# A change to a kernel

A Trainium2 kernel in raw Bass for eight cores. Each change is traced through the code before it is run; then its result is given, and at the end why.

## The inputs

From the reference program:

~~~python
kernel_name = 'mk_macaron_d1_jaxref_1024_676659'
def setup_inputs(seed: int = 0):
    np.random.seed(seed)
    _w = jnp.asarray
    def _L0_attn_setup():
        import jax, jax.numpy as jnp
        import numpy as np
        D_MODEL = 1024
        N_HEADS = 16
        HEAD_DIM = D_MODEL // N_HEADS
        WINDOW = 64
        HALF = WINDOW // 2
        CHUNK = WINDOW
        B, S = (4, 4096)
        key = jax.random.key(seed)
        ks = jax.random.split(key, 6)
        s = 0.02
        D = D_MODEL
        return {'x': jax.random.normal(ks[0], (B, S, D), jnp.float32), 'Wq': jax.random.normal(ks[1], (D, D), jnp.float32) * s, 'bq': jnp.zeros((D,), jnp.float32), 'Wk': jax.random.normal(ks[2], (D, D), jnp.float32) * s, 'bk': jnp.zeros((D,), jnp.float32), 'Wv': jax.random.normal(ks[3], (D, D), jnp.float32) * s, 'bv': jnp.zeros((D,), jnp.float32), 'Wo': jax.random.normal(ks[4], (D, D), jnp.float32) * s, 'bo': jnp.zeros((D,), jnp.float32)}
    _L0_attn_in = _L0_attn_setup()
    def _L0_ffn_setup():
        import jax, jax.numpy as jnp
        import numpy as np
        B, L, D = (2, 2048, 1024)
        E = 15
        H = D * 1
        K = 3
        T = 1.0
        key = jax.random.key(seed)
        ks = jax.random.split(key, 12)
        s = 0.02
        return {'x': jax.random.normal(ks[0], (B, L, D), dtype=jnp.float32), 'router_W': jax.random.normal(ks[1], (D, E), dtype=jnp.float32) * s, 'router_b': jnp.zeros((E,), dtype=jnp.float32), 'sW1': jax.random.normal(ks[2], (D, H), dtype=jnp.float32) * s, 'sb1': jnp.zeros((H,), dtype=jnp.float32), 'sW2': jax.random.normal(ks[3], (H, D), dtype=jnp.float32) * s, 'sb2': jnp.zeros((D,), dtype=jnp.float32), 'eW1': jax.random.normal(ks[4], (E, D, H), dtype=jnp.float32) * s, 'eb1': jnp.zeros((E, H), dtype=jnp.float32), 'eW2': jax.random.normal(ks[5], (E, H, D), dtype=jnp.float32) * s, 'eb2': jnp.zeros((E, D), dtype=jnp.float32)}
    _L0_ffn_in = _L0_ffn_setup()
    _d = {
        "L0_attn_x": _L0_attn_in["x"],
        "L0_attn_Wq": _L0_attn_in["Wq"],
        "L0_attn_bq": _L0_attn_in["bq"],
        "L0_attn_Wk": _L0_attn_in["Wk"],
        "L0_attn_bk": _L0_attn_in["bk"],
        "L0_attn_Wv": _L0_attn_in["Wv"],
        "L0_attn_bv": _L0_attn_in["bv"],
        "L0_attn_Wo": _L0_attn_in["Wo"],
        "L0_attn_bo": _L0_attn_in["bo"],
        "L0_ffn_router_W": _L0_ffn_in["router_W"],
        "L0_ffn_router_b": _L0_ffn_in["router_b"],
        "L0_ffn_sW1": _L0_ffn_in["sW1"],
        "L0_ffn_sb1": _L0_ffn_in["sb1"],
        "L0_ffn_sW2": _L0_ffn_in["sW2"],
        "L0_ffn_sb2": _L0_ffn_in["sb2"],
        "L0_ffn_eW1": _L0_ffn_in["eW1"],
        "L0_ffn_eb1": _L0_ffn_in["eb1"],
        "L0_ffn_eW2": _L0_ffn_in["eW2"],
        "L0_ffn_eb2": _L0_ffn_in["eb2"],
    }
    _x0 = _d["L0_attn_x"]
    _d["L0_attn_x"] = jax.random.normal(jax.random.fold_in(jax.random.key(seed), 1), (1, 16384, 1024), dtype=_x0.dtype)
    del _x0
    return _d
~~~

## The kernel

This version passes the check below. Parts that the changes do not touch are left out, as marked.

~~~python
import numpy as np
from contextlib import ExitStack
import concourse.bass as bass
import concourse.mybir as mybir
from concourse.bass_utils import run_bass_kernel_spmd
F32 = mybir.dt.float32
BF16 = mybir.dt.bfloat16
I32 = mybir.dt.int32
U32 = mybir.dt.uint32
AF = mybir.ActivationFunctionType
ALU = mybir.AluOpType
AX = mybir.AxisListType
P = 128
D = 1024
DC = 8
TOWN = 2048
HALO = 32
TX = TOWN + 2 * HALO
NE = 15
NH = 16
HD = 64
# ... lines 22 to 25 left out
SEQ = 16384
FAR = 1048576.0
CAP1, CAP3 = 512, 640
# ... lines 29 to 35 stand in the diff
class Sig:
    def __init__(self, es, nc, name, book):
        self.h = es.enter_context(nc.semaphore(name))
        self.n = 0
        self.book = book.setdefault(name, {})
    def up(self, key, by=1):
        self.n += by
        self.book[key] = self.n
        return self.h, by
# ... lines 45 to 48 left out
    def again(self, by=1):
        return self.h, by
    def at(self, key):
        return self.h, self.book.get(key, 1)
# ... lines 53 to 57 left out
    def at(self, off, shape, dt):
        self.k += 1
        return self.nc.alloc_sbuf_tensor_at(f"m{self.k}", shape, dt, offset=off).ap()
    def take(self, shape, dt):
        sz = 1
        for d in shape[1:]:
            sz *= d
        sz *= 2 if dt == BF16 else 4
        o = self.off
        self.off = (o + sz + 31) // 32 * 32
        return self.at(o, shape, dt)
def emit(nc, book):
# ... lines 70 to 91 left out
    zd3 = nc.dram_tensor("zd3", [TOWN + 1, D], BF16).ap()
    wb = nc.dram_tensor("wb", [NE + 1, 2, P, DC * D], BF16).ap()
    Yd1 = nc.dram_tensor("Yd1", [NB1 * P, D], F32).ap()
    Yd3 = nc.dram_tensor("Yd3", [NB3 * P, D], F32).ap()
    es = ExitStack()
    with es:
        def sig(name):
            return Sig(es, nc, name, book)
        A0 = 16512
        mem = Mem(nc, A0)
        R = mem.take([P, 17, D], F32)
# ... lines 103 to 105 left out
        zT = mem.take([P, DC, TX], BF16)
        XB0 = mem.off
        xb = [mem.take([P, D], BF16) for _ in range(4)]
# ... lines 109 to 111 left out
        H = mem.take([P, DC, 512], BF16)
        YS0 = mem.off
        Ys = [mem.take([P, D], F32) for _ in range(2)]
# ... lines 115 to 127 left out
        idx = mem.take([P, NBX], U32)
        flag = mem.take([P, 1], I32)
# ... lines 130 to 135 stand in the diff
        basE = mem.take([P, NE], F32)
        den = mem.take([P, 17], F32)
# ... lines 138 to 141 left out
        XB5 = R[:, 16, 0:512].bitcast(BF16)
        XT5 = R[:, 16, 512:1024].bitcast(BF16).rearrange("p (c t) -> p c t", t=P)
# ... lines 144 to 179 left out
        bank = [es.enter_context(nc.psum_tensor(f"bk{i}", [P, 512], F32)).ap() for i in range(8)]
        bankh = [b.bitcast(BF16) for b in bank]
# ... lines 182 to 189 left out
        swst = [sig(f"shared_w_written{m}") for m in range(2)]
        mvr = sig("ln_var_ready")
# ... lines 192 to 198 stand in the diff
        lga = sig("logits_less_max")
        lge = sig("logits_exp")
        pfx = sig("prefix_ready")
        posd = sig("pos_done")
# ... lines 203 to 205 left out
        idr = sig("idx_ready")
# ... lines 207 to 211 left out
        gx = [sig(f"rows_gathered{i}") for i in range(5)]
        yst = [sig(f"y_stored{i}") for i in range(2)]
# ... lines 214 to 253 left out
        def load_wb(sy, tag):
            u = units[tag]
            _, e, m = tag
            if e == "s":
                sy.wait_ge(*swst[m - 1].at("end"))
                e = NE
            else:
                sy.wait_ge(*cvt[e].at("end"))
            if u - 4 in last_user:
                s, key = last_user[u - 4]
                sy.wait_ge(*s.at(key))
            sy.dma_start(ring[:, u % 4].rearrange("p c n -> p (c n)"), wb[e, m - 1]
                         ).then_inc(*wh[u % 4].up(u, 16))
        def keep_shared(sy, m):
            u = units[("p1", "s", m)]
            sy.wait_ge(*wl[u % 4].at(u))
            sy.dma_start(wb[NE, m - 1], ring[:, u % 4].rearrange("p c n -> p (c n)")
                         ).then_inc(*swst[m - 1].up("end", 16))
        def issue_w(g, tag, src):
# ... lines 273 to 276 left out
                s, key = last_user[u - 4]
                g.wait_ge(*s.at(key))
# ... lines 279 to 284 stand in the diff
                return 512 * g, w
            sh = (ps, "s")
            ge = early[-1]
            last_user[units[sh + (1,)]] = (m1d, (ps, "s", ge, 7))
            last_user[units[sh + (2,)]] = (m2d, (ps, "s", ge, len(groups[ge]) - 1, 1))
            lastsub = {}
            for i, (r, b0, nb) in enumerate(subs):
# ... lines 292 to 296 left out
            tseq, hseq, yseq = {}, {}, {}
            seq = []
            ng = len(groups)
            pieces = []
            for g in early:
                pieces += [("s1", g, dh) for dh in range(8)]
                pieces += [("s2", g, b, n) for b in range(len(groups[g])) for n in range(2)]
            def piece(turned):
                if pieces and groups[pieces[0][1]][-1] <= turned:
                    seq.append(pieces.pop(0))
# ... lines 307 to 318 stand in the diff
            for r in range(NRA):
                seq.append(("ra", r))
                piece(nch)
            seq.append(("pos", 0))
            piece(nch)
            for r in range(NRB):
                seq.append(("rb", r))
                piece(nch)
# ... lines 327 to 359 left out
            xg = xb + [XB5]
# ... lines 361 to 394 left out
            for i in range(nsub):
                for b in range(subs[i][2]):
# ... lines 397 to 403 left out
            ybank = bank[4:7]
            def flat(t):
# ... lines 406 to 411 stand in the diff
                    pe.wait_ge(*tev.at((ps, tseq[("gt", i, b)])))
                pe_need_w(pe, (ps, subs[i][0], 1))
                wt = wslot((ps, subs[i][0], 1))
                for dh in range(8):
                    n = hseq[("m1", i, dh)]
                    if n >= 2:
                        pe.wait_ge(*hr.at((ps, n - 2)))
                    for c in range(DC):
                        mm = pe.matmul(bank[2 + n % 2][:, 0:w], wt[:, c, dh * P:(dh + 1) * P],
                                       XT[:, c, 0:w] if subs[i][2] == 4 else XT5[:, c, :],
                                       start=(c == 0), stop=(c == DC - 1))
                    mm.then_inc(*(m1d.again() if again else m1d.up((ps, i, dh))))
            def mm2(pe, i, blocks, again=False):
                wt = wslot((ps, subs[i][0], 2))
# ... lines 426 to 428 left out
                for b in blocks:
                    for n in range(2):
# ... lines 431 to 433 left out
                        for c in range(DC):
                            mm = pe.matmul(ybank[q % 3], H[:, c, b * P:b * P + P],
                                           wt[:, c, 512 * n:512 * n + 512],
                                           start=(c == 0), stop=(c == DC - 1))
                        mm.then_inc(*(m2d.again() if again else m2d.up((ps, i, b, n))))
            def pe_prog(pe):
                cnt = pe.alloc_register(f"rows_of_expert_{ps}")
                for it in seq:
                    k = it[0]
                    if k == "t":
                        j = it[1]
                        n = tseq[it]
                        if j == 0 and load_x:
                            pe.wait_ge(*ld.at("end"))
                        pe.wait_ge(*zr.at((ps, j)))
                        if n >= 2:
# ... lines 450 to 456 stand in the diff
                        j = it[1]
                        pe.wait_ge(*tev.at((ps, tseq[("t", j)])))
                        for c in range(DC):
                            mm = pe.matmul(lgb[0:cn[j], j, :], zT[:, c, j * P:j * P + cn[j]], rWb[:, c, :],
                                           start=(c == 0), stop=(c == DC - 1))
                        mm.then_inc(*lgd.up((ps, j)))
                    elif k == "pos":
# ... lines 464 to 467 left out
                    elif k == "ivp":
# ... lines 469 to 472 left out
                        for q in range(TOPK):
                            mm = pe.matmul(invb, Ab[j % 2][:, q, :],
                                           Bb[j % 2][:, q].rearrange("p a b -> p (a b)"),
                                           start=(j == 0 and q == 0), stop=(j == nch - 1 and q == TOPK - 1))
                        mm.then_inc(*abd.up((ps, j)))
                    elif k == "s1":
                        _, g, dh = it
                        n = hseq[it]
                        c0, w = gcols(g)
                        if dh == 0:
                            for j in groups[g]:
                                pe.wait_ge(*tev.at((ps, tseq[("t", j)])))
                            pe_need_w(pe, sh + (1,))
                        if n >= 2:
                            pe.wait_ge(*hr.at((ps, n - 2)))
                        wt = wslot(sh + (1,))
                        for c in range(DC):
                            mm = pe.matmul(bank[2 + n % 2][:, 0:w], wt[:, c, dh * P:(dh + 1) * P],
                                           zT[:, c, c0:c0 + w], start=(c == 0), stop=(c == DC - 1))
                        mm.then_inc(*m1d.up((ps, "s", g, dh)))
                    elif k == "m1":
                        i = it[1]
                        r, _, nb = subs[i]
                        if not split:
                            mm1(pe, i, nb)
                        elif nb == 4:
                            if i == 0:
                                pe.wait_ge(*idr.at(ps))
                            pe.reg_load(cnt, nint[0:1, r:r + 1])
                            with pe.If_lt(cnt, 3 * P + 1):
                                mm1(pe, i, 3)
                            with pe.Else():
                                mm1(pe, i, 4, True)
                        else:
                            pe.wait_ge(*tev.at((ps, tseq[("gt", i, 0)])))
                            with pe.If_lt(cnt, 4 * P + 1):
                                skipped(pe).then_inc(*m1d.up_all([(ps, i, dh) for dh in range(8)]))
                            with pe.Else():
                                mm1(pe, i, 1, True)
                    elif k == "s2":
                        _, g, b, n = it
                        q = yseq[it]
                        w = cn[groups[g][b]]
# ... lines 516 to 521 left out
                        for c in range(DC):
                            mm = pe.matmul(ybank[q % 3][0:w, :], H[:, c, b * P:b * P + w],
                                           wt[:, c, 512 * n:512 * n + 512], start=(c == 0), stop=(c == DC - 1))
                        mm.then_inc(*m2d.up((ps, "s", g, b, n)))
                    elif k == "m2":
                        _, i, b = it
                        if not split or (subs[i][2] == 4 and b < 3):
                            mm2(pe, i, [b])
                        else:
                            with pe.If_lt(cnt, (3 * P if subs[i][2] == 4 else 4 * P) + 1):
                                skipped(pe).then_inc(*m2d.up_all([(ps, i, b, n) for n in range(2)]))
                            with pe.Else():
                                mm2(pe, i, [b], True)
                    elif k == "gt":
                        _, i, b = it
                        n = tseq[it]
                        h = home(i, b)
                        pe.wait_ge(*gx[h].at((ps, i)))
                        if n >= 2:
                            pe.wait_ge(*tev.at((ps, n - 2)))
                        pt = bankh[n % 2].rearrange("p (c t) -> p c t", t=P)
                        for c in range(DC):
                            mm = pe.transpose(pt[:, c, :], xg[h][:, c * P:(c + 1) * P], ident)
                        mm.then_inc(*tdn.up((ps, n)))
                    elif k == "bt":
                        j = it[1]
                        n = tseq[("bi", j)]
                        pe.wait_ge(*cwr.at(ps))
                        if n >= 2:
                            pe.wait_ge(*tev.at((ps, n - 2)))
                        pe.transpose(bankh[n % 2][0:16, 0:P], cwb[:, j, :], ident).then_inc(*tdn.up((ps, n)))
                    elif k == "bi":
                        j = it[1]
                        pe.wait_ge(*tev.at((ps, tseq[it])))
                        for h2 in range(2):
                            q = yseq[("bi", j, h2)]
                            if q >= 3:
                                pe.wait_ge(*yev.at((ps, q - 3)))
                            pe.matmul(ybank[q % 3][0:cn[j], :], cwT[:, j % 2, 0:cn[j]],
                                      biasT[0:16, 512 * h2:512 * h2 + 512],
                                      start=True, stop=True).then_inc(*m2d.up((ps, "bi", j, h2)))
            def relu1(s, i, again=False):
                w = P * subs[i][2]
                for dh in range(8):
                    n = hseq[("m1", i, dh)]
                    s.wait_ge(*m1d.at((ps, i, dh)))
                    s.activation(H[:, dh, 0:w], bank[2 + n % 2][:, 0:w], AF.Relu,
                                 bias=eb1c[:, dh, subs[i][0]:subs[i][0] + 1]
                                 ).then_inc(*(hr.again() if again else hr.up((ps, n))))
            def act_prog(s):
                cnt = s.alloc_register(f"rows_of_expert_act_{ps}")
                if load_x:
                    for g in range(4):
                        s.dma_start(R[:, 4 * g:4 * g + 4, :],
                                    x[512 * g:512 * g + 512, :].rearrange("(j p) d -> p j d", p=P)
                                    ).then_inc(*xs[g].up("x", 16))
                    s.dma_start(R[0:2 * HALO, 16, :], x[TOWN:TX, :]).then_inc(*xs[4].up("x", 16))
                for it in seq:
                    k = it[0]
                    if k == "st":
# ... lines 582 to 602 stand in the diff
                        pt = bankh[n % 2].rearrange("p (c t) -> p c t", t=P)
                        s.copy(zT[:, :, j * P:j * P + cn[j]], pt[:, :, 0:cn[j]]).then_inc(*tev.up((ps, n)))
# ... lines 605 to 608 left out
                    elif k == "s1":
# ... lines 610 to 613 left out
                        s.activation(H[:, dh, 0:w], bank[2 + n % 2][:, 0:w], AF.Relu,
                                     bias=sb1c[:, dh:dh + 1]).then_inc(*hr.up((ps, n)))
                    elif k == "m1":
# ... lines 617 to 621 left out
                        else:
                            with s.If_lt(cnt, 4 * P + 1):
                                s.wait_ge(*m1d.at((ps, i, 7)))
                                s.nop().then_inc(*hr.up_all([(ps, hseq[("m1", i, dh)]) for dh in range(8)]))
                            with s.Else():
                                relu1(s, i, True)
                    elif k == "gt":
                        _, i, b = it
                        n = tseq[it]
                        s.wait_ge(*tdn.at((ps, n)))
                        if i == 0:
                            s.wait_ge(*idr.at(ps))
                        pt = bankh[n % 2].rearrange("p (c t) -> p c t", t=P)
                        s.copy(xt(i, b), pt).then_inc(*tev.up((ps, n)))
                    elif k == "bt":
                        j = it[1]
                        n = tseq[("bi", j)]
                        s.wait_ge(*tdn.at((ps, n)))
                        if j >= 2:
                            s.wait_ge(*m2d.at((ps, "bi", j - 2, 1)))
                        s.copy(cwT[:, j % 2, :], bankh[n % 2][0:16, 0:P]).then_inc(*tev.up((ps, n)))
            def dve_prog(v):
                def bce(t):
                    return t.unsqueeze(2).broadcast_to((P, nch, NE))
                if load_x:
# ... lines 647 to 662 left out
                    v.nop().then_inc(*cs.up("split"))
                for it in seq:
                    k = it[0]
                    if k == "st":
# ... lines 667 to 691 stand in the diff
                        for j in range(nch):
                            v.wait_ge(*lgd.at((ps, j)))
# ... lines 694 to 704 left out
                    elif k == "ra" and it[1] == 1:
# ... lines 706 to 713 left out
                        v.nop().then_inc(*lga.up(ps))
# ... lines 715 to 728 left out
                    elif k == "ra" and it[1] == 3:
# ... lines 730 to 747 left out
                        v.nop().then_inc(*pfx.up(ps))
# ... lines 749 to 760 left out
                    elif k == "rb" and it[1] == 0:
# ... lines 762 to 778 left out
                        v.nop().then_inc(*posr.up(ps))
# ... lines 780 to 804 left out
                    elif k == "ivd":
# ... lines 806 to 821 left out
                        v.nop().then_inc(*abr.up((ps, j)))
                    elif k == "idx":
# ... lines 824 to 830 left out
                        v.nop().then_inc(*idr.up(ps))
                    elif k == "cw":
# ... lines 833 to 845 left out
                        v.nop().then_inc(*cwr.up(ps))
# ... lines 847 to 855 left out
                    elif k == "m2":
                        _, i, b = it
                        yb = ybn[(i, b)]
                        if yb >= 2:
                            v.wait_ge(*yst[yb % 2].at((ps, yb - 2)))
# ... lines 861 to 874 left out
            def sp_prog(sy):
                if load_x:
                    sy.dma_start(Ys[1][0:1, :], bv).then_inc(*ldh.up("bv", 16))
                    sy.dma_start(Ys[1][1:2, :], bo).then_inc(*ldh.up("bo", 16))
                    sy.dma_start(cf, cft).then_inc(*ldh.up("cf", 16))
                    sy.dma_start(colc, colb).then_inc(*ldh.up("colc", 16))
                    sy.dma_start(rbb, rbias.partition_broadcast(P)).then_inc(*ldh.up("rbb", 16))
                    sy.dma_start(eb1c, eb1.rearrange("p (c e) -> p c e", e=NE)).then_inc(*ldh.up("end", 16))
                    sy.wait_ge(*cs.at("split"))
                    hz = Ys[0][0:1, 0:512].bitcast(BF16)
                    sy.dma_start(zd1[0:1, :], hz).then_inc(*ld2.up("z1", 16))
                    sy.dma_start(zd3[0:1, :], hz).then_inc(*ld2.up("z3", 16))
                    for row, home in ((0, 64), (1, 32)):
                        for q in range(3):
                            sy.dma_start(biasT[home + q:home + q + 1, :],
                                         XT[row:row + 1, 2 * q:2 * q + 2, :].rearrange("p a b -> p (a b)")
                                         ).then_inc(*ld2.up("end", 16))
# ... lines 892 to 931 stand in the diff
                    g.dma_start(maskb, masks).then_inc(*ld.up("mask", 16))
                    g.dma_start(biasT[0:NE, :], eb2).then_inc(*ld.up("eb2", 16))
                    g.dma_start(biasT[NE:NE + 1, :], sb2).then_inc(*ld.up("end", 16))
                for n, (tag, W) in enumerate(first_w):
# ... lines 936 to 941 stand in the diff
                gather(0)
                if load_x:
# ... lines 944 to 947 left out
                for i in range(nsub):
                    r = subs[i][0]
                    first, last = i == 0 or subs[i - 1][0] != r, lastsub[r] == i
                    if first and r + 1 < NE and (load_x or r + 1 in DIRECT):
# ... lines 952 to 966 left out
            with nc.If(fv > 0):
                with nc.Block(no_gpsimd_drain=True) as blk:
# ... lines 969 to 980 left out
                    def _(pe):
                        n = q = 0
                        for e in range(NE):
                            pe.wait_ge(*fbw.at((ps, e)))
                            for gi in range(ng):
                                c0, w = gcols(gi)
                                for dh in range(8):
                                    if n >= 2:
                                        pe.wait_ge(*fbh.at((ps, n - 2)))
                                    for c in range(DC):
                                        mm = pe.matmul(bank[2 + n % 2][:, 0:w],
                                                       ring[:, 2, c, dh * P:(dh + 1) * P],
                                                       zT[:, c, c0:c0 + w], start=(c == 0), stop=(c == DC - 1))
                                    mm.then_inc(*fbm1.up((ps, n)))
                                    n += 1
                                pe.wait_ge(*fbh.at((ps, n - 1)))
                                for b, j in enumerate(groups[gi]):
                                    for h2 in range(2):
                                        if q >= 3:
                                            pe.wait_ge(*fbr.at((ps, q - 3)))
                                        for c in range(DC):
                                            mm = pe.matmul(ybank[q % 3][0:cn[j], :], H[:, c, b * P:b * P + cn[j]],
                                                           ring[:, 3, c, 512 * h2:512 * h2 + 512], start=(c == 0), stop=(c == DC - 1))
                                        mm.then_inc(*fbm2.up((ps, e, j, h2)))
                                        q += 1
                    @blk.scalar
                    def _(s):
                        n = 0
                        for e in range(NE):
                            for gi in range(ng):
                                w = gcols(gi)[1]
                                for dh in range(8):
                                    s.wait_ge(*fbm1.at((ps, n)))
                                    s.activation(H[:, dh, 0:w], bank[2 + n % 2][:, 0:w], AF.Relu,
                                                 bias=eb1c[:, dh, e:e + 1]).then_inc(*fbh.up((ps, n)))
# ... lines 1016 to 1030 left out
        def attention(first_w, next_wb):
# ... lines 1032 to 1114 left out
            cvs = [("cv", e, m, c) for e in CONV_A for m in range(2) for c in (0, 2, 4, 6)]
            for s in range(8):
# ... lines 1117 to 1123 stand in the diff
                        b = 2 * s + 4 + i // 2
                        if b <= 15 or (b == 16):
                            fa += vitem(b)[i % 2:i % 2 + 1]
                    else:
                        if s + 2 <= 8:
                            fb += kitem(s + 2)[2 * (i - 4):2 * (i - 4) + 2]
# ... lines 1130 to 1141 stand in the diff
                        js = (2 * s + 8, 2 * s + 9)
                        if i < 6:
# ... lines 1144 to 1189 left out
            def pe_prog(pe):
                for it in seq:
                    k = it[0]
                    if k == "t2":
# ... lines 1194 to 1197 left out
                        for c in range(DC):
                            mm = pe.transpose(bk[:, c, 0:w], zs[j % 2][0:w, c * P:(c + 1) * P], ident[0:w, 0:w])
                        mm.then_inc(*fld.up(it))
                    elif k in ("K", "Q"):
# ... lines 1202 to 1209 left out
                        for c in range(DC):
                            mm = pe.matmul(bk[:, 0:w], wt[:, c, do * P:(do + 1) * P],
                                           zTg[g % 2][:, c, c0:c0 + w], start=(c == 0), stop=(c == DC - 1))
                        mm.then_inc(*fld.up(it))
# ... lines 1214 to 1238 left out
                    elif k == "sc":
# ... lines 1240 to 1263 left out
                        mm.then_inc(*scd.up(u))
                    elif k == "tr":
# ... lines 1266 to 1274 left out
                        mm.then_inc(*ptd.up(u))
                    elif k == "av":
# ... lines 1277 to 1284 left out
                        for part in range(2):
                            kn = P if part == 0 else 64
                            for e in (0, 2, 1, 3):
                                h = 4 * hq + e // 2 + 2 * (e % 2)
                                r0 = HD * (h % 2)
                                mm = pe.matmul(pc[r0:r0 + HD, e % 2, :],
# ... lines 1291 to 1293 left out
                        mm.then_inc(*avd.up(u))
            def act_prog(s):
                for it in seq:
                    k = it[0]
                    if k == "s2a":
# ... lines 1299 to 1302 left out
                        s.activation(rstd[0:w, a:b], mv[0:w, a:b, 1], AF.Sqrt,
                                     bias=epsc[0:w, :]).then_inc(*sdr.up(("a", js)))
                    elif k == "z2":
                        j = it[1]
                        w = P if j < 16 else 64
                        s.wait_ge(*nrr.at(("a", j)))
# ... lines 1309 to 1311 left out
                        s.activation(zs[j % 2][0:w, :], R[0:w, j, :], AF.Identity, bias=nmr[0:w, j:j + 1],
                                     scale=rstd[0:w, j:j + 1]).then_inc(*zr.up(("a", j)))
# ... lines 1314 to 1339 left out
                    elif k == "K":
# ... lines 1341 to 1345 left out
                        s.activation(KT[g % 3][:, do, 0:w], bank[6 + fseq[it] % 2][:, 0:w], AF.Identity,
                                     bias=bkc[:, do:do + 1]).then_inc(*fla.up(it))
                    elif k == "Q":
# ... lines 1349 to 1352 left out
                        s.activation(QT[g % 2][:, do, :], bank[6 + fseq[it] % 2][:, 0:256], AF.Identity,
                                     bias=bqc[:, do:do + 1], scale=0.125).then_inc(*fla.up(it))
# ... lines 1355 to 1366 left out
                    elif k == "tr":
# ... lines 1368 to 1371 left out
                        pt = bankh[4].rearrange("p (a h t) -> p a h t", a=2, t=P)
                        s.copy(PT[u % 2][:, 0], pt[:, 0])
                        s.copy(PT[u % 2][0:64, 1], pt[0:64, 1]).then_inc(*ptr.up(u))
# ... lines 1375 to 1383 left out
            def dve_prog(v):
                for it in seq:
                    k = it[0]
                    if k == "ca":
# ... lines 1388 to 1394 left out
                        v.nop().then_inc(*cmb.up(("a", (j, q))))
                    elif k == "s2a":
# ... lines 1397 to 1399 left out
                        for n, j in enumerate(js):
                            v.bn_stats(st6[0:w, n, 0, :], R[0:w, j, 0:512])
                            v.bn_stats(st6[0:w, n, 1, :], R[0:w, j, 512:1024])
                        v.drain()
                        for n, j in enumerate(js):
# ... lines 1405 to 1410 stand in the diff
                        a, b = js[0], js[-1] + 1
                        v.wait_ge(*sdr.at(("a", js)))
                        v.reciprocal(rstd[0:w, a:b], rstd[0:w, a:b])
                        v.drain()
                        v.scalar_tensor_tensor(out=nmr[0:w, a:b], in0=mv[0:w, a:b, 0], scalar=-1.0,
                                               in1=rstd[0:w, a:b],
                                               op0=ALU.mult, op1=ALU.mult)
                        v.drain()
                        ins = v.nop()
                        for j in js[:1]:
                            ins.then_inc(*nrr.up(("a", j)))
# ... lines 1422 to 1437 left out
                    elif k == "sc":
# ... lines 1439 to 1442 left out
                        for half in range(2):
                            ins = v.tensor_reduce(out=nmx[u % 2][:, 2 * half:2 * half + 2],
                                                  in_=sbk(u)[half][:, 0:384].rearrange("p (a b) -> p a b", b=192),
                                                  axis=AX.X, op=ALU.max, negate=True)
# ... lines 1447 to 1451 left out
            def pool_prog(g):
                for it in seq:
# ... lines 1454 to 1458 left out
                    elif k == "cg":
# ... lines 1460 to 1467 left out
                        g.indirect_dma_start(Yg[bf][0:w, :], None, Yd1, bass.IndirectOffsetOnAxis(
                            ap=Sc[0:w, q, j:j + 1], axis=0)).then_inc(*gy[bf].up(("a", (j, q)), 16))
# ... lines 1470 to 1484 left out
        def tail(groups, late):
# ... lines 1486 to 1517 left out
            def pe_prog(pe):
                for it in seq:
                    if it[0] == "sm1":
                        g = it[1]
                        for dh in range(8):
# ... lines 1523 to 1531 left out
                            mm.then_inc(*m1d.up(("t", n)))
                    elif it[0] == "sm2":
                        g = it[1]
                        pe.wait_ge(*hr.at(("t", hs[(g, 7)])))
                        for b in range(4):
                            for n in range(2):
# ... lines 1538 to 1547 left out
                                mm.then_inc(*m2d.up(("t", q)))
            def act_prog(s):
                for it in seq:
                    if it[0] == "sm1":
                        g = it[1]
                        for dh in range(8):
                            n = hs[(g, dh)]
                            s.wait_ge(*m1d.at(("t", n)))
                            s.activation(H[:, dh, :], bank[2 + n % 2], AF.Relu,
                                         bias=sb1c[:, dh:dh + 1]).then_inc(*hr.up(("t", n)))
            def dve_prog(v):
                for it in seq:
                    if it[0] == "c":
                        j = it[1]
                        for q in range(TOPK):
# ... lines 1563 to 1567 left out
                            v.nop().then_inc(*cmb.up(("t", n)))
# ... lines 1569 to 1623 left out
        groups, _ = ffn("p3", 16, [0, 1], CAP3, zd3, Yd3, NB3, subs3, False,
                        [], CONV_3, [], True)
        tail(groups, [2, 3])
def build_program():
    book = {}
# ... lines 1629 to 1706 left out
    return np.ascontiguousarray(np.concatenate(parts, axis=0)).reshape(1, SEQ, D).astype(np.float32)
~~~

## The check

Each version is built for the chip and then run in the instruction-level simulator with its race detector on. The run must end, and the outputs must be finite and agree with the reference within bounds. A version can fail by a data race, a semaphore race, a deadlock, NaN or inf, wrong values, a read of memory that it has not written, or a refusal by the build. The simulator fills memory that was never written with NaN and refuses most reads of bytes that still belong to an earlier tile.

## Change 1, to the kernel above

~~~diff
--- before.py
+++ after.py
@@ -29,7 +29,8 @@
 NB1, NB3 = NE * CAP1 // P, NE * CAP3 // P
 NBX = 80
 NRA, NRB, RA_EXP = 5, 3, 1
-CONV_1, CONV_A, CONV_3, DIRECT = (12, 13), (0, 1, 2, 3, 5, 6, 7, 8), (10, 11), (4, 9, 14)
+ST_A = 14
+CONV_1, CONV_A, CONV_3, DIRECT = (12, 13), (0, 1, 2, 3, 5, 6, 7, 9), (10,), (4, 8, 11, 14)
 C_ID, C_UP, C_IO, C_ON = 0, 128, 256, 384
 F_IO, F_VAL, F_INV, F_PIX, F_EPS = 0, 15, 32, 49, 50
 NCF = 52
@@ -130,6 +131,7 @@
         nint = mem.take([P, NE], I32)
         st6 = mem.take([P, 4, 2, 6], F32)
         mv = mem.take([P, 17, 2], F32)
+        mv3 = mem.take([P, 17, 2], F32)
         rstd = mem.take([P, 17], F32)
         nmr = mem.take([P, 17], F32)
         nbc = mem.take([P, NE], F32)
@@ -192,7 +194,7 @@
         sdr = sig("ln_std_ready")
         nrr = sig("ln_scale_ready")
         zr = sig("z_ready")
-        zst = [sig(f"z_stored{i}") for i in range(4)]
+        zst = [sig(f"z_stored{i}") for i in range(6)]
         tdn = sig("transposed")
         tev = sig("transposed_out")
         lgd = sig("logits_done")
@@ -279,6 +281,9 @@
             g.dma_start(ring[:, u % 4], src.rearrange("(c p) n -> p c n", p=P)).then_inc(*wl[u % 4].up(u, 16))
         def ffn(ps, nch, early, cap, zd, Yd, nblk, subs, load_x, first_w, converted, next_w, split):
             groups = [list(range(4 * q, min(4 * q + 4, nch))) for q in range((nch + 3) // 4)]
+            zb = xb if load_x else xb + [XB5, XT5.rearrange("p c t -> p (c t)")]
+            nz = len(zb)
+            mvp = mv if load_x else mv3
             cn = [P if j < 16 else 2 * HALO for j in range(17)]
             def gcols(g):
                 w = sum(cn[j] for j in groups[g])
@@ -307,12 +312,15 @@
             seq.append(("st", 0))
             seq.append(("z", 0))
             for j in range(nch):
-                if j % 4 == 2 and j // 4 + 1 < ng:
+                if load_x and j % 4 == 2 and j // 4 + 1 < ng:
                     seq.append(("st", j // 4 + 1))
+                if not load_x and j == 0:
+                    seq.append(("st", ng - 1))
                 if j + 1 < nch:
                     seq.append(("z", j + 1))
                 seq.append(("t", j))
-                piece(j - 1)
+                if load_x:
+                    piece(j - 1)
                 if j >= 1:
                     seq.append(("lg", j - 1))
             seq.append(("lg", nch - 1))
@@ -406,6 +414,10 @@
                 return t[:, 0:nch, :].rearrange("p a b -> p (a b)")
             def skipped(pe):
                 return pe.matmul(bank[7][0:16, 0:16], ident[:, 0:16], ident[:, 0:16], start=True, stop=True)
+            def st_chunks(g):
+                if load_x:
+                    return groups[g][0], groups[g][-1] + 1
+                return (0, 12) if g == 0 else (12, 16)
             def mm1(pe, i, nb, again=False):
                 w = P * nb
                 for b in range(subs[i][2]):
@@ -450,7 +462,7 @@
                             pe.wait_ge(*tev.at((ps, n - 2)))
                         pt = bankh[n % 2].rearrange("p (c t) -> p c t", t=P)
                         for c in range(DC):
-                            mm = pe.transpose(pt[:, c, 0:cn[j]], xb[j % 4][0:cn[j], c * P:(c + 1) * P],
+                            mm = pe.transpose(pt[:, c, 0:cn[j]], zb[j % nz][0:cn[j], c * P:(c + 1) * P],
                                               ident[0:cn[j], 0:cn[j]])
                         mm.then_inc(*tdn.up((ps, n)))
                     elif k == "lg":
@@ -582,21 +594,21 @@
                         g = it[1]
                         if g == 0 and load_x:
                             s.wait_ge(*ldh.at("end"))
-                        a, b = groups[g][0], groups[g][-1] + 1
+                        a, b = st_chunks(g)
                         s.wait_ge(*mvr.at((ps, g)))
                         w = cn[a]
-                        s.activation(rstd[0:w, a:b], mv[0:w, a:b, 1], AF.Sqrt,
+                        s.activation(rstd[0:w, a:b], mvp[0:w, a:b, 1], AF.Sqrt,
                                      bias=epsc[0:w, :]).then_inc(*sdr.up((ps, g)))
                     elif k == "z":
                         j = it[1]
                         s.wait_ge(*nrr.at((ps, j // 4)))
-                        if j >= 4:
-                            s.wait_ge(*tdn.at((ps, tseq[("t", j - 4)])))
-                            s.wait_ge(*zst[j % 4].at((ps, j - 4)))
+                        if j >= nz:
+                            s.wait_ge(*tdn.at((ps, tseq[("t", j - nz)])))
+                            s.wait_ge(*zst[j % nz].at((ps, j - nz)))
                         w = cn[j]
-                        s.activation(xb[j % 4][0:w, :], R[0:w, j, :], AF.Identity, bias=nmr[0:w, j:j + 1],
+                        s.activation(zb[j % nz][0:w, :], R[0:w, j, :], AF.Identity, bias=nmr[0:w, j:j + 1],
                                      scale=rstd[0:w, j:j + 1]).then_inc(*zr.up((ps, j)))
-                    elif k == "t":
+                    elif k == "t" and load_x:
                         j = it[1]
                         n = tseq[it]
                         s.wait_ge(*tdn.at((ps, n)))
@@ -667,25 +679,35 @@
                         g = it[1]
                         if load_x:
                             v.wait_ge(*xs[g].at("x"))
-                        for n, j in enumerate(groups[g]):
+                        todo = [j for j in groups[g] if load_x or j >= ST_A]
+                        for n, j in enumerate(todo):
                             w = cn[j]
                             v.bn_stats(st6[0:w, n, 0, :], R[0:w, j, 0:512])
                             v.bn_stats(st6[0:w, n, 1, :], R[0:w, j, 512:1024])
                         v.drain()
-                        for n, j in enumerate(groups[g]):
+                        for n, j in enumerate(todo):
                             w = cn[j]
-                            v.bn_aggr(mv[0:w, j, :], st6[0:w, n].rearrange("p a b -> p (a b)"))
+                            v.bn_aggr(mvp[0:w, j, :], st6[0:w, n].rearrange("p a b -> p (a b)"))
                         v.drain()
                         v.nop().then_inc(*mvr.up((ps, g)))
-                        a, b = groups[g][0], groups[g][-1] + 1
+                        a, b = st_chunks(g)
+                        w = cn[a]
                         v.wait_ge(*sdr.at((ps, g)))
                         v.reciprocal(rstd[0:w, a:b], rstd[0:w, a:b])
                         v.drain()
-                        v.scalar_tensor_tensor(out=nmr[0:w, a:b], in0=mv[0:w, a:b, 0], scalar=-1.0,
+                        v.scalar_tensor_tensor(out=nmr[0:w, a:b], in0=mvp[0:w, a:b, 0], scalar=-1.0,
                                                in1=rstd[0:w, a:b],
                                                op0=ALU.mult, op1=ALU.mult)
                         v.drain()
                         v.nop().then_inc(*nrr.up((ps, g)))
+                        for h in range(g + 1, (b + 3) // 4):
+                            nrr.book[(ps, h)] = nrr.n
+                    elif k == "t" and not load_x:
+                        j = it[1]
+                        n = tseq[it]
+                        v.wait_ge(*tdn.at((ps, n)))
+                        pt = bankh[n % 2].rearrange("p (c t) -> p c t", t=P)
+                        v.tensor_copy(zT[:, :, j * P:j * P + P], pt).then_inc(*tev.up((ps, n)))
                     elif k == "ra" and it[1] == 0:
                         if load_x:
                             v.wait_ge(*ld2.at("end"))
@@ -892,40 +914,62 @@
                 for j in range(nch):
                     sy.wait_ge(*zr.at((ps, j)))
                     sy.dma_start(zd[P * j + 1:P * j + 1 + cn[j], :],
-                                 xb[j % 4][0:cn[j], :]).then_inc(*zst[j % 4].up((ps, j), 16))
+                                 zb[j % nz][0:cn[j], :]).then_inc(*zst[j % nz].up((ps, j), 16))
                     if load_x and j in (9, 13):
                         keep_shared(sy, 1 + (j > 9))
                 if not load_x:
                     for r, m in ((0, 2), (1, 1), (1, 2)):
                         load_wb(sy, (ps, r, m))
+                cnt = sy.alloc_register(f"rows_of_expert_sp_{ps}")
                 for i in range(nsub):
                     r, b0 = subs[i][0:2]
+                    if split and i == 0:
+                        sy.wait_ge(*idr.at(ps))
+                    if split and subs[i][2] == 4:
+                        sy.reg_load(cnt, nint[0:1, r:r + 1])
                     if not load_x and lastsub[r] == i and r + 2 <= NE and r + 2 not in DIRECT:
                         load_wb(sy, (ps, r + 2, 1) if r + 2 < NE else ("t", "s", 1))
                     for b in range(subs[i][2]):
                         yb = ybn[(i, b)]
                         sy.wait_ge(*yev.at((ps, yseq[("m2", i, b, 1)])))
-                        sy.dma_start(Yd[P * (b0 + b):P * (b0 + b + 1), :],
-                                     Ys[yb % 2]).then_inc(*yst[yb % 2].up((ps, yb), 16))
+                        if split and (subs[i][2] == 1 or b == 3):
+                            with sy.If_lt(cnt, (4 * P if subs[i][2] == 1 else 3 * P) + 1):
+                                sy.nop().then_inc(*yst[yb % 2].up((ps, yb), 16))
+                            with sy.Else():
+                                sy.dma_start(Yd[P * (b0 + b):P * (b0 + b + 1), :],
+                                             Ys[yb % 2]).then_inc(*yst[yb % 2].again(16))
+                        else:
+                            sy.dma_start(Yd[P * (b0 + b):P * (b0 + b + 1), :],
+                                         Ys[yb % 2]).then_inc(*yst[yb % 2].up((ps, yb), 16))
                     if not load_x and lastsub[r] == i and r + 2 <= NE and r + 2 not in DIRECT:
                         load_wb(sy, (ps, r + 2, 2) if r + 2 < NE else ("t", "s", 2))
                 for yb in (len(ybn) - 2, len(ybn) - 1):
                     sy.wait_ge(*yst[yb % 2].at((ps, yb)))
             def pool_prog(g):
+                cnt = g.alloc_register(f"rows_of_expert_pool_{ps}")
                 def gather(i):
                     r, b0, nb = subs[i]
                     if i == 0:
                         g.wait_ge(*idr.at(ps))
-                        for j in range(nch - 4, nch):
-                            g.wait_ge(*zst[j % 4].at((ps, j)))
+                        for j in range(nch - nz, nch):
+                            g.wait_ge(*zst[j % nz].at((ps, j)))
                             g.wait_ge(*tdn.at((ps, tseq[("t", j)])))
+                    if split:
+                        g.reg_load(cnt, nint[0:1, r:r + 1])
                     for b in range(nb):
                         h = home(i, b)
                         before = [q for q in range(i) if subs[q][2] == nb]
                         if before:
                             g.wait_ge(*tdn.at((ps, tseq[("gt", before[-1], b)])))
-                        g.indirect_dma_start(xg[h], None, zd, bass.IndirectOffsetOnAxis(
-                            ap=idx[:, b0 + b:b0 + b + 1], axis=0)).then_inc(*gx[h].up((ps, i), 16))
+                        if split and (nb == 1 or b == 3):
+                            with g.If_lt(cnt, (4 * P if nb == 1 else 3 * P) + 1):
+                                g.nop().then_inc(*gx[h].up((ps, i), 16))
+                            with g.Else():
+                                g.indirect_dma_start(xg[h], None, zd, bass.IndirectOffsetOnAxis(
+                                    ap=idx[:, b0 + b:b0 + b + 1], axis=0)).then_inc(*gx[h].again(16))
+                        else:
+                            g.indirect_dma_start(xg[h], None, zd, bass.IndirectOffsetOnAxis(
+                                ap=idx[:, b0 + b:b0 + b + 1], axis=0)).then_inc(*gx[h].up((ps, i), 16))
                 if load_x:
                     g.dma_start(cb, cbt).then_inc(*ld.up("cb", 16))
                     g.dma_start(rWb, rW.rearrange("(c p) e -> p c e", p=P)).then_inc(*ld.up("rW", 16))
@@ -936,6 +980,9 @@
                     if load_x:
                         g.wait_ge(*xs[(0, 2, 4, 4)[n]].at("x"))
                     issue_w(g, tag, W)
+                if not load_x:
+                    for j in range(nch - nz, nch):
+                        g.wait_ge(*zst[j % nz].at((ps, j)))
                 for e in converted:
                     for m in range(2):
                         convert(g, e, m, 0, DC)
@@ -1117,7 +1164,7 @@
                 for i in range(8):
                     u = 8 * s + i
                     seq.append(cvs.pop(0))
-                    fa, fb = [], []
+                    fa, fb, fc = [], [], []
                     if i < 4:
                         if s + 1 < 8:
                             fb += qitem(s + 1)[2 * i:2 * i + 2]
@@ -1130,12 +1177,15 @@
                         if s >= 1:
                             b = 2 * (s - 1) + (i - 4) // 2
                             fa += [("O", b, (i - 4) % 2)]
+                            if i % 2 and b < ST_A:
+                                fc += [("s3", b)]
                     seq.append(("sc", u))
                     seq += fa
                     seq.append(("nm", u))
                     if u >= 1:
                         seq.append(("tr", u - 1))
                     seq += fb
+                    seq += fc
                     if u >= 2:
                         seq.append(("av", u - 2))
                     if s + 4 < 8:
@@ -1405,6 +1455,13 @@
                             v.bn_aggr(mv[0:w, j, :], st6[0:w, n].rearrange("p a b -> p (a b)"))
                         v.drain()
                         v.nop().then_inc(*mvr.up(("a", js)))
+                    elif k == "s3":
+                        j = it[1]
+                        v.drain()
+                        v.bn_stats(st6[:, 3, 0, :], R[:, j, 0:512])
+                        v.bn_stats(st6[:, 3, 1, :], R[:, j, 512:1024])
+                        v.drain()
+                        v.bn_aggr(mv3[:, j, :], st6[:, 3].rearrange("p a b -> p (a b)"))
                     elif k == "s2b":
                         js = it[1]
                         w = P if js[0] < 16 else 64
~~~

### Trace

1. The hunks, in order.
 - Constants: `ST_A = 14`, and new `CONV_A`, `CONV_3`, `DIRECT` tuples.
 - Memory: new `mv3` of [P,17,2] fp32 (136 bytes).
 - Semaphores: `zst` grows from 4 to 6.
 - `ffn`: `zb`, `nz` and `mvp` are added, and the p3 order of `st` and `piece` changes.
 - `st_chunks` is added, and the PE "t" reads `zb`.
 - ACT: `st`, `z`, and "t" only when `load_x`.
 - DVE: partial stats, the `nrr.book` aliases, and a new "t" branch that increments `tev`.
 - SP and Pool: conditional stores and gathers, with nops that add 16 to `yst` and `gx`.
 - Pool: an added `zst` wait before `convert`.
 - Attention: the new item "s3" fills `mv3`.

2. Expert sets. (12,13), (0,1,2,3,5,6,7,9), (10) and (4,8,11,14) name each of 0..14 once. `cvs` has 8·2·4 = 64 items, and 8 rounds of 8 pops empty it. SP loads r+2 when it is not in DIRECT and Pool issues r+1 when it is, so 8, 9 and 11 change sides consistently.

3. "s3". For s=1..7 and i=5,7, b = 2(s-1)+(i-4)//2 gives 0..13, after both halves of "O" in `seq`. `st6[:, 3]` is outside the two entries `s2a` uses, and a drain stands before and between the stages. Is any `mv3` entry unwritten? Tiles 14 and 15 come from `todo` in p3 group 3. The DVE line that adds "O" into R is left out. `mv3` needs about 160 bytes; the total cannot be formed.

4. p3 statistics. `st 0` has `todo` empty and covers 0..11. `nrr.book` is aliased for h in range(1,3), that is 1 and 2. `st 3` computes 14 and 15 and covers 12..15; range(4,4) is empty. ACT runs st0, z0, st3, z1, while DVE waits `sdr` 0 and then 3. No cycle arises, and z4 finds `(ps,1)` in the book.

5. z slots. With nz=6, j=6 reuses slot 0 after `tdn` of tile 0 and `zst[0]` of tile 0. The last six, 10..15, occupy slots 4,5,0,1,2,3. `gather(0)` waits for all six stores and transposes. Could the ACT copy into XT5 overtake the store from slot 5? That copy needs the gathered data, then `gx`, then `tdn`, so the store has ended. Both extra slots are in R tile 16, which p3 does not use with nch=16.

6. Skipped gather. If the count is at most 384, block 3 is not fetched but PE still transposes `xg[h]`. Is it unwritten? xb[3] and XB5 hold z tiles from slots 3 and 4, so the contents are finite. The related matmuls are skipped under the same thresholds. `gx[h]` rises only after the preceding transpose of that home, which waited on the former `gx`. The earlier DMA has fully landed, so the nop cannot mix with its partial increments.

7. Skipped store. SP's nop for yb follows `yev`, and DVE waits for `yst` of yb-2 before its m2 work, so the previous 16 are complete. SP reads `nint` after `idr`. An unwritten Yd3 block holds only rows above the expert's count. The Trainium skill says DMA semaphores step by 16 and compute ones by 1; a nop adding 16 is a small doubt about the build.

8. Pieces. Removing `piece(j - 1)` in p3 leaves more of the 32 early pieces for later calls. The lines that flush the rest (327 to 359) are left out.

9. The moved evacuation. The DVE line `v.tensor_copy(zT[:, :, j * P:j * P + P], pt).then_inc(*tev.up((ps, n)))` reads PSUM as bf16 into SBUF, which is legal for VectorE. ACT still runs `s.copy(xt(i, b), pt).then_inc(*tev.up((ps, n)))` for "gt" and a like line for "bt". Can increments of the two engines meet one wait? PE's "lg" 15 waits for `tev` of t15 before any gt or bt transpose, and ACT copies only after those. At run time, all 16 DVE increments precede ACT's.

10. The numbers in the waits are another matter. `up` does `self.n += by` and `self.book[key] = self.n`, so targets follow the order in which engine programs are emitted, not time. Before the change one engine owned `tev` in p3, so both orders agreed.
 Let p3 begin at count B, with G ACT increments for gt and bt.
 - DVE emitted before ACT: t0..t15 get B+1..B+16 and gt/bt get B+17 onwards. This is correct.
 - ACT emitted before DVE: gt/bt get B+1..B+G, and t0 gets B+G+1.

11. Running the second case. PE issues t0 and t1; after t1, "lg" 0 waits `tev >= B+G+1`. DVE copies tiles 0 and 1 and raises `tev` to B+2 at most. ACT's copies need transposes that PE would issue later. G is at least one per gathered block (up to 75 in p3), so the target is unreachable. PE stops, `tdn` stops, and DVE and ACT stop behind it. The second pass with `book` only repeats these values.

12. Which order holds? The lines that hand the programs to the block (952 to 966) are left out. The printed definitions run pe, act, dve, sp, pool in `ffn` and pe, act, dve, pool in `attention`, and the fallback block prints `def _(pe)` and then `@blk.scalar`, with no DVE program between them. The change aliases `nrr.book` by hand but does nothing of the kind for `tev`. The printed convention therefore points to ACT before DVE.

13. Weighing. Slots, statistics, skipped blocks and weight sets close on quoted waits. The nop by 16, the piece flush and the space total are minor unknowns. The serious one is the shared `tev` counter: with the printed order of programs, PE waits in p3 for a count that only its own later work could produce, on every schedule. The forecast is a hang, held with moderate confidence because the dispatch lines are unseen.

Verdict before the run: it deadlocks (chance of passing: 42 in 100).

### Result

The version deadlocked.

~~~text
DeadlockException: Deadlock detected!
simulate(): machine quiescent with 5 timeline(s) still parked — deadlock:
  Core 0: PE waits for ACT, ACT waits for PE.
  The program has branches, so an instruction said to be still to come may never run.
  Core 0: PE is stuck at I-25344 (EventSemaphore, just before kernel.py:472): transposed_out (Sem145) is 96 and must be >= 186. ACT I-32113 (TensorCopy, kernel.py:647) would add 1, but comes 68 instructions after I-32045, where ACT is stuck; 104 more instructions would add to it.
  Core 0: ACT is stuck at I-32045 (EventSemaphore, just before kernel.py:609): transposed (Sem144) is 96 and must be >= 97. PE I-25362 (Matmult, kernel.py:465) would add 1, but comes 18 instructions after I-25344, where PE is stuck; 104 more instructions would add to it.
  Core 0: DVE is stuck at I-32926 (EventSemaphore, just before kernel.py:710): transposed (Sem144) is 96 and must be >= 97. PE I-25362 (Matmult, kernel.py:465) would add 1, but comes 18 instructions after I-25344, where PE is stuck; 104 more instructions would add to it.
  Core 0: SP is stuck at I-33744 (EventSemaphore, just before kernel.py:916): z_ready (Sem137) is 42 and must be >= 43. ACT I-32047 (Activation, kernel.py:609) would add 1, but comes 2 instructions after I-32045, where ACT is stuck; 7 more instructions would add to it.
  Core 0: PL is stuck at I-34149 (EventSemaphore): z_stored4 (Sem142) is 16 and must be >= 32. SP I-33749 (DMACopy, kernel.py:916) would add 16, but comes 5 instructions after I-33744, where SP is stuck.
~~~

## Trying a fix

Steps 10 and 11 found this. PE's wait before kernel.py:472 is "lg" 0: transposed_out begins p3 at B = 94, ACT's G = 91 gt/bt numbers come first, so t0 gets 186, while DVE stops at 96. A repair can reserve B+1..B+16 whatever the emission order.

~~~diff
--- before.py
+++ after.py
@@ -449,4 +449,7 @@
                                            start=(c == 0), stop=(c == DC - 1))
                         mm.then_inc(*(m2d.again() if again else m2d.up((ps, i, b, n))))
+            if not load_x:
+                for j in range(nch):
+                    tev.up((ps, tseq[("t", j)]))
             def pe_prog(pe):
                 cnt = pe.alloc_register(f"rows_of_expert_{ps}")
@@ -708,5 +711,5 @@
                         v.wait_ge(*tdn.at((ps, n)))
                         pt = bankh[n % 2].rearrange("p (c t) -> p c t", t=P)
-                        v.tensor_copy(zT[:, :, j * P:j * P + P], pt).then_inc(*tev.up((ps, n)))
+                        v.tensor_copy(zT[:, :, j * P:j * P + P], pt).then_inc(*tev.again())
                     elif k == "ra" and it[1] == 0:
                         if load_x:
~~~

The sixteen t targets become 95..110 and ACT's follow from 111, matching execution: "lg" 15 makes PE wait for t15 before any gt or bt transpose. Totals stay equal, and left-out waits read the same book. The patch relies on tseq being filled before pe_prog is defined, which is likely. Conditional gathers and stores, with their nops adding 16, and the left-out piece flush could still hide a second fault. Chance of passing: 77 in 100.

The patched version stopped with an error in the simulator.

~~~text
RuntimeError: Attempt to update semaphore #163 rows_gathered3 but it's being used by a software dma
~~~

### A second try, on top of the first

The first fault is gone and another that it hid shows. Only p3 has split set, and `gather(0)` follows `idr`, past "lg" 0. There, for block 3, the arm under 3 * P + 1 runs `g.nop().then_inc(*gx[h].up((ps, i), 16))`. Home 3 is xb[3], whose semaphore is rows_gathered3, and Pool's indirect DMAs own it as a software-DMA semaphore; the simulator refuses a nop's update of it. The change's nop sets this off. PE still waits for 16 per block, and a Pool DMA can supply the count. Gathering 16 rows of the same block does so under the same waits, still sparing the other 112. The SP nop on `yst` likewise stands in for a DMA; whether it too would be refused is unshown, and a 16-row store replaces it.

~~~diff
--- before.py
+++ after.py
@@ -938,5 +938,6 @@
                         if split and (subs[i][2] == 1 or b == 3):
                             with sy.If_lt(cnt, (4 * P if subs[i][2] == 1 else 3 * P) + 1):
-                                sy.nop().then_inc(*yst[yb % 2].up((ps, yb), 16))
+                                sy.dma_start(Yd[P * (b0 + b):P * (b0 + b) + 16, :],
+                                             Ys[yb % 2][0:16, :]).then_inc(*yst[yb % 2].up((ps, yb), 16))
                             with sy.Else():
                                 sy.dma_start(Yd[P * (b0 + b):P * (b0 + b + 1), :],
@@ -967,5 +968,6 @@
                         if split and (nb == 1 or b == 3):
                             with g.If_lt(cnt, (4 * P if nb == 1 else 3 * P) + 1):
-                                g.nop().then_inc(*gx[h].up((ps, i), 16))
+                                g.indirect_dma_start(xg[h][0:16, :], None, zd, bass.IndirectOffsetOnAxis(
+                                    ap=idx[0:16, b0 + b:b0 + b + 1], axis=0)).then_inc(*gx[h].up((ps, i), 16))
                             with g.Else():
                                 g.indirect_dma_start(xg[h], None, zd, bass.IndirectOffsetOnAxis(
~~~

Both arms now raise gx and yst by DMAs from the same engine, of the same kind and count. Their bytes lie within those of the full transfer, so every ordering wait still covers them. Sixteen rows use an index range like the printed partial gather. New risks are Ys rows left unwritten when a block is skipped, and a late fault in the left-out piece flush or the combination of unwritten Yd3 rows. Chance of passing: 73 in 100.

The patched version passed the check.

The run confirms the reserved `tev` numbers and, within one patch, both 16-row transfers: a cure, not tried on a chip. It gives up part of the skipping, as 16 rows still move per skipped block. No run shows that the `yst` nop needed replacing. "Only p3 has split set" rests on left-out lines. "For block 3" is a guess too, since the message names a semaphore but no block, and `home` is left out.

## Why change 1 failed

The rule for the first fault comes from the code of `Sig.up`: a target is the sum of the increments booked up to and including its own, in the order in which the engine programs are emitted. It equals the value that its own increment reaches at run time only if the increments that come before it then add up to the same sum. Before the change ACT made these increments alone in p3, so its own program order kept both alike. The hand-over lines are left out, but the number in the message fixes ACT before DVE. The unreachable wait follows from the emitted values, so a chip would hang too.

The second fault has another rule, which the second message states: the simulator refuses an engine's update of a semaphore that a software DMA uses. So an arm that must still raise a semaphore used by Pool's DMAs cannot do it with a nop; here a smaller Pool DMA does it. Before the change each gather into a home was a DMA, so nothing else raised `gx`. Whether a chip would go wrong with the nop is not shown.

The trace in hindsight. Steps 10 and 11 decided the first fault and hold, and the result bears out the order that step 12 inferred.

The second fault lay in steps 6 and 13. Step 6 showed that the nop cannot mix with an earlier DMA's partial increments, but did not ask whether an instruction that is not a DMA may raise `gx` at all. Step 7 doubted the nop only for the build, and step 13 counted it as minor and the skipped blocks as closed, which they were not. The build accepted both nops; the simulator refused the one on a `gx` semaphore while running. No message speaks of the one on `yst`, and whether it ran before the stop is not shown.

The patched version passed with the piece flush of step 8 and the space of step 3 as the change left them, so neither was a fault in the check.

To carry over. When a change moves some increments of a semaphore to another engine, and wait targets are booked while the engine programs are emitted, compare the emission order with the run order and compute the first wait's target against the increments possible before it. When an arm skips a DMA, ask also which kind of instruction may raise that DMA's semaphore in its place.
